# A change to a kernel

A Trainium2 kernel in raw Bass for eight cores. Each change is traced through the code before it is run; then its result is given, and at the end why.

## The inputs

From the reference program:

~~~python
kernel_name = 'mk_recurrent_d1_jaxref_1024_4f5734'
def setup_inputs(seed: int = 0):
    np.random.seed(seed)
    _w = jnp.asarray
    def _L0_attn_setup():
        import jax, jax.numpy as jnp
        import numpy as np
        B, S, D, H = (4, 4096, 1024, 16)
        DH = D // H
        key = jax.random.key(seed)
        ks = jax.random.split(key, 6)
        std = 0.02
        return {'hidden_states': jax.random.normal(ks[0], (B, S, D), jnp.float32), 'Wq': jax.random.normal(ks[1], (D, D), jnp.float32) * std, 'bq': jnp.zeros((D,), jnp.float32), 'Wqa': jax.random.normal(ks[2], (D, H), jnp.float32) * std, 'bqa': jnp.zeros((H,), jnp.float32), 'Wk': jax.random.normal(ks[3], (D, D), jnp.float32) * std, 'bk': jnp.zeros((D,), jnp.float32), 'Wka': jax.random.normal(ks[4], (D, H), jnp.float32) * std, 'bka': jnp.zeros((H,), jnp.float32), 'Wt': jax.random.normal(ks[5], (D, D), jnp.float32) * std, 'bt': jnp.zeros((D,), jnp.float32)}
    _L0_attn_in = _L0_attn_setup()
    def _L0_ffn_setup():
        import jax, jax.numpy as jnp
        import numpy as np
        import math
        BETA = 0.9
        THRESHOLD = 1.0
        NUM_STEPS = 5
        ALPHA = 2.0
        @jax.custom_vjp
        def spike_fn(u):
            return (u > 0).astype(u.dtype)
        def _spike_fwd(u):
            return (spike_fn(u), u)
        def _spike_bwd(u, g):
            s = jnp.pi / 2.0 * ALPHA * u
            return (g * (ALPHA / 2.0) / (1.0 + s * s),)
        spike_fn.defvjp(_spike_fwd, _spike_bwd)
        key = jax.random.key(seed)
        k1, k2, k3 = jax.random.split(key, 3)
        n_embd = 1024
        x = jax.random.normal(k1, (4, 2048, n_embd), dtype=jnp.float32)
        W_fc = jax.random.normal(k2, (4 * n_embd, n_embd), dtype=jnp.float32) / math.sqrt(n_embd)
        W_proj = jax.random.normal(k3, (n_embd, 4 * n_embd), dtype=jnp.float32) / math.sqrt(4 * n_embd)
        return {'x': x, 'W_fc': W_fc, 'W_proj': W_proj}
    _L0_ffn_in = _L0_ffn_setup()
    _d = {
        "L0_attn_hidden_states": _L0_attn_in["hidden_states"],
        "L0_attn_Wq": _L0_attn_in["Wq"],
        "L0_attn_bq": _L0_attn_in["bq"],
        "L0_attn_Wqa": _L0_attn_in["Wqa"],
        "L0_attn_bqa": _L0_attn_in["bqa"],
        "L0_attn_Wk": _L0_attn_in["Wk"],
        "L0_attn_bk": _L0_attn_in["bk"],
        "L0_attn_Wka": _L0_attn_in["Wka"],
        "L0_attn_bka": _L0_attn_in["bka"],
        "L0_attn_Wt": _L0_attn_in["Wt"],
        "L0_attn_bt": _L0_attn_in["bt"],
        "L0_ffn_W_fc": _L0_ffn_in["W_fc"],
        "L0_ffn_W_proj": _L0_ffn_in["W_proj"],
    }
    _x0 = _d["L0_attn_hidden_states"]
    _d["L0_attn_hidden_states"] = jax.random.normal(jax.random.fold_in(jax.random.key(seed), 1), (8, 4096, 1024), dtype=_x0.dtype)
    del _x0
    return _d
~~~

## The kernel

This version passes the check below. Parts that the changes do not touch are left out, as marked.

~~~python
import numpy as np
import ml_dtypes
from contextlib import ExitStack
import concourse.bass as bass
import concourse.mybir as mybir
from concourse.bass_utils import run_bass_kernel_spmd
F32 = mybir.dt.float32
BF16 = mybir.dt.bfloat16
AF = mybir.ActivationFunctionType
ALU = mybir.AluOpType
AX = mybir.AxisListType
S, D, H, DH, CH = 4096, 1024, 16, 64, 8
# ... lines 13 to 15 left out
for _ in range(5):
    _a = _a * 0.9 + 1.0
TAUS = [c / _a for c in (1.0, 1.9, 2.81, 3.71, 4.439)]
NB, T0 = 16, 256
NT = 32
NJ = 32
G0 = 2 * NJ
NG = NB * NJ
LAG = 3
DIRECT = 26
NSTG = 8
# ... lines 27 to 41 stand in the diff
M0 = SK0 + 67
FB = M0 + 39
BN_AT = {prep_slot(m) + t: 2 * m + t for m in range(4, NB) for t in range(2)}
RSTD_AT = {prep_slot(m) + 1 + t: 2 * m + t for m in range(4, NB) for t in range(2)}
NORM_AT = {prep_slot(m) + 2 + t: 2 * m + t for m in range(4, NB) for t in range(2)}
TR_AT = {prep_slot(m) + 5 + cp: (m, cp) for m in range(4, NB) for cp in range(4)}
XT_STORE_AT = {prep_slot(m) + 4: m for m in range(4, NB)}
XN_STORE_AT = {prep_slot(m) + 9: m for m in range(4, NB)}
WQ_AT = {64: (0, 3), 68: (3, 6), 72: (6, 8)}
WK_AT = {WK0 + 3 * i: 8 + i for i in range(8)}
BN1_AT = {2: 4, 4: 5, 12: 6, 14: 7}
NORM1_AT = {6: 4, 7: 5, 17: 6, 18: 7}
FIRST_ORDER = (2, 3, 0, 1)
# ... lines 55 to 72 stand in the diff
    return [f"{t}_{n}" for n in names]
PET = counts(["wqa", "rowq", "bcq"] + stage("q", ["mt", "bc", "den", "ptr"] + [f"ex{f}" for f in range(CH)])
             + ["wkb", "rowk", "bck"] + stage("k", ["mt", "bc", "den", "ptr"] + [f"ex{f}" for f in range(CH)]))
TTS = [f"tt{f}{nh}" for f in range(CH) for nh in range(2)]
DVT = counts(["wqa", "rowq", "bcq"] + stage("q", ["rm", "mx", "dg", "sub", "rd", "ptt", "pbf0", "pbf1"] + TTS + ["sum", "b"])
             + ["wb", "wkb", "rowk", "bck"]
             + stage("k", ["rm", "mx", "dg", "sub", "rd", "ptt", "pbf0", "pbf1"] + TTS + ["sum", "b", "pk"]))
ACT_T = counts(["q_exp", "k_exp"])
def build_nc():
    nc = bass.Bass("TRN2", target_bir_lowering=False)
    x_d = nc.dram_tensor("x", [S, D], F32, kind="ExternalInput")
# ... lines 84 to 91 left out
    xn_d = nc.dram_tensor("xn_scratch", [NB, 128, CH * T0], BF16, kind="Internal")
    xtm_d = nc.dram_tensor("xtm_scratch", [NB, 128, 2 * D], BF16, kind="Internal")
# ... lines 94 to 99 left out
    with ExitStack() as ctx:
# ... lines 101 to 103 left out
        HR = e(nc.sbuf_tensor("HR", [128, 16384], BF16))
        XNF = e(nc.sbuf_tensor("XNF", [128, 4096], BF16))
        XNP = e(nc.sbuf_tensor("XNP", [128, 2048], BF16))
        XT = e(nc.sbuf_tensor("XT", [128, 2048], BF16))
        XS = e(nc.sbuf_tensor("XS", [128, 1024], F32))
        X = e(nc.sbuf_tensor("X", [128, 2048], F32))
        YS = e(nc.sbuf_tensor("YS", [128, 2048], F32))
# ... lines 111 to 113 left out
        I128 = e(nc.sbuf_tensor("I128", [128, 128], BF16))
        WAB = e(nc.sbuf_tensor("WAB", [128, 256], BF16))
        WXA = e(nc.sbuf_tensor("WXA", [128, 128], BF16))
        ONES = e(nc.sbuf_tensor("ONES", [128, 128], BF16))
        SMF = e(nc.sbuf_tensor("SMF", [128, 96], F32))
        SMB = e(nc.sbuf_tensor("SMB", [128, 104], BF16))
        PS = [e(nc.psum_tensor(f"PS{i}", [128, 512], F32)) for i in range(8)]
        sem = {n: e(nc.semaphore(n)) for n in DMA_SEMS + ENG_SEMS}
# ... lines 122 to 130 left out
        XTF = XT[:].bitcast(F32)
        XNPF = XNP[:].bitcast(F32)
        XNF512 = XNF[:].rearrange("p (b c t) -> p c b t", b=2, c=CH)
        XB = X[:].bitcast(BF16)
        XSB = XS[:].bitcast(BF16)
# ... lines 136 to 138 left out
        BCB, RM = SMB[:, 0:24], SMB[:, 24:40]
        DIAG, ROWA, BAB = SMB[0:16, 40:56], SMB[0:1, 56:72], SMB[0:1, 72:104]
        WA, WB = WAB[:, 0:128], WAB[:, 128:256]
        EM = XB[0:16, 0:1024]
        PBF = XB[0:16, 1024:2048]
        ENT = XB[:, 2048:2560]
# ... lines 145 to 147 left out
        CROW = XSB[0:1, 0:1024]
# ... lines 149 to 151 left out
        def ind(t, k):
            i = 5 * (t - 30) + k
            return AB1[:, i * 1024:(i + 1) * 1024]
        XTM = [XT[:, 0:1024], XT[:, 1024:2048], XNP[:, 0:1024], XNP[:, 1024:2048],
               XSB[:, 0:1024], XSB[:, 1024:2048]]
        STG1 = [AB2F[:, 8192 + i * 1024:8192 + (i + 1) * 1024] for i in range(8)]
        STG2 = [YS[:, 0:1024], YS[:, 1024:2048], CNTF, XS[:], X[:, 0:1024], X[:, 1024:2048], XTF, XNPF]
# ... lines 159 to 163 left out
        def h_slot(j):
            return HR[:, j * 512:(j + 1) * 512]
        def y_slot(t):
            return YS[:, t * 1024:(t + 1) * 1024] if t < 2 else HRF[:, 4096 + (t - 2) * 1024:5120 + (t - 2) * 1024]
        def prep_x(gt):
            return YS[:, (gt - 2) * 1024:(gt - 1) * 1024] if gt in (2, 3) else x_slot(gt)
        def x_slot(t):
            return X[:, (t % 2) * 1024:(t % 2) * 1024 + 1024]
        def xt_slot(gt):
            return (XNP if gt // 2 == 1 else XT)[:, (gt % 2) * 1024:(gt % 2) * 1024 + 1024]
        def xnf(b):
# ... lines 175 to 180 stand in the diff
            return H2[:, (g % 4) * 256:(g % 4) * 256 + 256]
        def cnt_slot(t):
            return CNT[:, (t % 2) * 1024:(t % 2) * 1024 + 1024]
        def stat(gt, i, n=1):
            return LNS[:, (gt % 2) * 16 + i:(gt % 2) * 16 + i + n]
        def pkw_slot(eb):
            return XT if eb % 2 == 0 else XNP
        def final_xn(m):
            return HR[:, (m % 2) * 2048:(m % 2) * 2048 + 2048]
        def final_cnt(t):
            return HR[:, 4096 + (t % 2) * 1024:4096 + (t % 2) * 1024 + 1024]
        def gate(t):
            return (XT if t % 2 == 0 else XNP)[:].bitcast(F32)
        def sync_prog(sp):
            def load_x(gt):
                if gt in (8, 9):
                    sp.wait_ge(sem["wcast"], 32 + 28 + gt - 8 + 1)
                elif gt >= 4:
                    sp.wait_ge(sem["norm"], gt - 3 if gt < 6 else gt - 1)
                sp.dma_start(prep_x(gt), x_d[gt * 128:(gt + 1) * 128, :]).then_inc(
                    sem[f"x{gt if gt < 4 else gt % 2}"], 16)
            def load_xtm(p, t):
                n = 32 * p + t
                if t == 0:
                    if p == 0:
                        sp.wait_ge(sem["st_xn"], 16 * (NB - 4))
                        sp.wait_ge(sem["st_xt"], 16 * (NB - 4))
                        sp.wait_ge(sem["qsc"], NB)
                        sp.wait_ge(sem["tr"], 4 * NB)
                    else:
                        sp.wait_ge(sem["ksc"], NB)
                i, c = xtm_use(p, t)
                if t >= 6:
                    sp.wait_ge(sem["pool"], n - 5)
                sp.dma_start(XTM[i], xtm_d[t // 2][:, (t % 2) * 1024:(t % 2) * 1024 + 1024]).then_inc(
                    sem[f"lp{i}"], 16)
            for gt in range(4):
                load_x(gt)
                if gt == 1:
                    sp.dma_start(I128[:], I128_d.ap()).then_inc(sem["li"], 16)
            for i in range(32):
# ... lines 222 to 227 left out
                    sp.dma_start(CNTF[0:1, 256:288], ba_d.ap()).then_inc(sem["lc"], 16)
                if i in (7, 8, 16, 17):
                    load_x(i - 3 if i < 9 else i - 10)
            for i in range(32):
                sp.wait_ge(sem["wcast"], 32 + i - 7)
                if i < 2:
                    sp.wait_ge(sem["norm"], 4)
                elif i == 2:
                    sp.wait_ge(sem["bias"], 5)
                elif i in (4, 5):
# ... lines 238 to 255 stand in the diff
                if g in WQ_AT:
                    for i in range(*WQ_AT[g]):
                        if i >= 3:
                            sp.wait_ge(sem["wqc"], i - 2)
                        elif i < 2:
                            sp.wait_ge(sem["ymm"], NJ)
                        else:
                            sp.wait_ge(sem["wcast"], 32 + 28)
                        sp.dma_start(STGQ[i % 3], WqkT_d[i]).then_inc(sem[f"lw{i % 3}"], 16)
# ... lines 265 to 281 stand in the diff
                    sp.dma_start(EM, MASK_d.ap()).then_inc(sem["le"], 16)
                for p, s0 in ((0, SQ0), (1, SK0)):
                    if s0 + 1 <= g < s0 + 33:
                        load_xtm(p, g - s0 - 1)
                if g + 5 in KSC_AT:
                    m = KSC_AT[g + 5]
                    if m < 2:
                        sp.wait_ge(sem["pool"], 32)
                    else:
                        sp.wait_ge(sem["ksc"], m - 1)
                    sp.dma_start(kxn(m), xn_d[m]).then_inc(sem[f"lk{m % 2}"], 16)
                if g in (M0 - 9, M0 + 0, M0 + 9, M0 + 18):
# ... lines 294 to 298 left out
                    sp.dma_start(X[:], Wt_d[eb]).then_inc(sem["lwt"], 16)
# ... lines 300 to 304 left out
            for nh in range(2):
                sp.wait_ge(sem["tadd_p"], 1)
                sp.dma_start(out_d[30 * 128:31 * 128, nh * 512:(nh + 1) * 512],
                             x_slot(30)[:, nh * 512:(nh + 1) * 512]).then_inc(sem["sot"], 16)
            for nh in range(2):
                sp.wait_ge(sem["tadd_d"], nh + 1)
# ... lines 311 to 313 left out
        def load_final(sp, t):
# ... lines 315 to 317 left out
            if t % 2 == 0:
                if t >= 4:
                    sp.wait_ge(sem["fmm"], 2 * (t - 2))
                sp.dma_start(final_xn(t // 2), xn_d[t // 2]).then_inc(sem[f"lx{(t // 2) % 2}"], 16)
            if t < DIRECT:
                if t >= 2:
                    sp.wait_ge(sem["fsilu"], t - 1)
# ... lines 325 to 332 left out
        def pool_prog(po):
            def xt_store(m):
                po.wait_ge(sem["norm"], 2 * m + 2)
                if m > 4:
                    po.wait_ge(sem["st_xt"], 16 * (m - 4))
                po.dma_start(xtm_d[m], XT[:]).then_inc(sem["st_xt"], 16)
            def xn_store(m):
                po.wait_ge(sem["trev"], 4 * m + 4)
                if m > 4:
                    po.wait_ge(sem["st_xn"], 16 * (m - 4))
                po.dma_start(xn_d[m], xn_out(m)).then_inc(sem["st_xn"], 16)
            def first_cnt_store(p):
                t = FIRST_ORDER[p]
                po.wait_ge(sem["spk"], 5 * (p + 1))
                po.dma_start(cnt_d[t], cnt_slot(t)).then_inc(sem[f"st_cnt{t % 2}"], 16)
            def cnt_store(b, t):
                po.wait_ge(sem["spk"], 10 * b + 5 * (t + 1))
                po.dma_start(cnt_d[2 * b + t], cnt_slot(t)).then_inc(sem[f"st_cnt{t}"], 16)
            def out_store(t):
                po.wait_ge(sem["fadd"], t + 1)
                po.dma_start(out_d[t * 128:(t + 1) * 128, :], x_slot(t)).then_inc(sem[f"so{t % 2}"], 16)
            for i in range(32):
                po.wait_ge(sem[f"w{i % 8}"], 16 * (i // 8 + 1))
                po.tensor_copy(fc_dst(i), STG1[i % 8]).then_inc(sem["wcast"], 1)
            for i in range(32):
                po.wait_ge(sem[f"w{i % 8}"], 16 * (4 + i // 8 + 1))
                po.tensor_copy(pr_dst(i), STG2[i % 8]).then_inc(sem["wcast"], 1)
            for g in range(G0, NG):
                b, j = g // NJ, g % NJ
                if g - 3 in WQ_AT:
                    for i in range(*WQ_AT[g - 3]):
                        if i == 0:
                            po.wait_ge(sem["ymm"], NJ)
                        po.wait_ge(sem[f"lw{i % 3}"], 16 * (i // 3 + 1))
                        po.tensor_copy(HR[:, i * 1024:(i + 1) * 1024], STGQ[i % 3]).then_inc(sem["wqc"], 1)
                if g - 3 in WK_AT:
                    i = WK_AT[g - 3]
                    if i == 8:
                        po.wait_ge(sem["spk"], 10)
                    po.wait_ge(sem["lw2"], 16 * (i - 5))
                    po.tensor_copy(HR[:, i * 1024:(i + 1) * 1024], XS[:]).then_inc(sem["wqc"], 1)
                if g in XT_STORE_AT:
                    xt_store(XT_STORE_AT[g])
                if g in XN_STORE_AT:
                    xn_store(XN_STORE_AT[g])
                if g in CNT1_AT:
                    first_cnt_store(CNT1_AT[g])
                if 3 <= b <= DIRECT // 2 and j in (16, 26):
# ... lines 381 to 394 stand in the diff
            po.wait_ge(sem["so0"], 16 * (NT // 2 - 1))
            po.wait_ge(sem["so1"], 16 * (NT // 2 - 1))
        def pe_prog(pe):
            def transposes(m, cp):
                n = 4 * m + cp
                bank = PS[6 + cp % 2 if m < 4 else 7]
                if cp == 0:
                    pe.wait_ge(sem["norm"], 2 * m + 2)
                if n == 16:
                    pe.wait_ge(sem["yev_d"], 4)
                if m < 4 and n >= 2:
                    pe.wait_ge(sem["trev"], n - 1)
                if m >= 4:
                    pe.wait_ge(sem["trev"], n)
                for ci in range(2):
                    c = 2 * cp + ci
                    for t in range(2):
                        ins = pe.matmul(bank[:, ci * 256 + t * 128:ci * 256 + (t + 1) * 128],
                                        xt_slot(2 * m + t)[:, c * 128:(c + 1) * 128], I128[:], start=True, stop=True)
                ins.then_inc(sem["tr"], 1)
# ... lines 415 to 417 left out
            def first_hmm(j):
                pe.wait_ge(sem["wcast"], 4 * (j // 4) + 4)
                if j == 0:
                    pe.wait_ge(sem["trev"], 8)
                if j >= 2:
                    pe.wait_ge(sem["relu"], j - 1)
                for c in range(CH):
                    ins = pe.matmul(PS[4 + j % 2][:], fc_cols(j, c), XNF512[:, c], start=(c == 0), stop=(c == 7))
                ins.then_inc(sem["hmm"], 1)
            def first_ymm(j):
                pe.wait_ge(sem["wcast"], 32 + j + 1)
                pe.wait_ge(sem["sqr"], j + 1)
                if j == 0:
                    pe.wait_ge(sem["relu"], NJ)
                    pe.wait_ge(sem["trev"], 16)
                for t in (2, 0, 1, 3):
                    for nh in range(2):
                        ins = pe.matmul(PS[2 * t + nh][:], h_slot(j)[:, t * 128:(t + 1) * 128],
                                        AB2[:, j * 1024 + nh * 512:j * 1024 + (nh + 1) * 512],
                                        start=(j == 0), stop=(j == NJ - 1))
                    if j == NJ - 1 and t != 3:
                        ins.then_inc(sem["y0"], 1)
                ins.then_inc(sem["ymm"], 1)
            def hmm(b, j):
                g = b * NJ + j
                if j == 0:
                    pe.wait_ge(sem[f"lf{b % 2}"], 16 * (b // 2))
                if g >= G0 + 2:
                    pe.wait_ge(sem["relu"], g - NJ - 1)
                else:
                    pe.wait_ge(sem["yev_d" if j else "yev_a"], 1)
                for c in range(CH):
                    ins = pe.matmul(PS[4 + j % 2][:, 0:256], fc_cols(j, c),
                                    xnf(b)[:, c * 256:(c + 1) * 256], start=(c == 0), stop=(c == 7))
                ins.then_inc(sem["hmm"], 1)
            def ymm(g):
# ... lines 454 to 456 left out
                for t in range(2):
                    for nh in range(2):
                        if j == 0:
                            pe.wait_ge(sem["yev_d" if nh else "yev_a"], 2 + t if b == 2 else 2 * b - 1 + t)
                        ins = pe.matmul(PS[2 * t + nh][:], h2[:, t * 128:(t + 1) * 128],
                                        AB2[:, j * 1024 + nh * 512:j * 1024 + (nh + 1) * 512],
                                        start=(j == 0), stop=(j == NJ - 1))
                ins.then_inc(sem["ymm"], 1)
            def weight_scores(wbase, acol, dc):
                for fc in range(CH):
                    w = wbase + fc * 1024 + dc * 128
                    ins = pe.matmul(PS[6][:, dc * 16:(dc + 1) * 16], HR[:, w:w + 128],
                                    WAB[:, acol + fc * 16:acol + (fc + 1) * 16], start=(fc == 0), stop=(fc == 7))
                return ins
# ... lines 471 to 474 left out
                pe.matmul(PS[6][0:1, 128:144], ONES[0:1, 0:1], BAB[0:1, brow:brow + 16],
                          start=False, stop=True).then_inc(sem["pet"], 1)
            def bias_spread(p):
                pe.wait_ge(sem["dvt"], DVT["row" + p])
                pe.matmul(PS[6][:, 144:160], ONES[0:1, :], ROWA, start=True, stop=True).then_inc(sem["pet"], 1)
            def scores(bank, xn):
                for t in range(2):
                    o = PS[bank][:, t * 16:(t + 1) * 16]
                    for c in range(CH):
                        ins = pe.matmul(o, xn[:, c * 256 + t * 128:c * 256 + t * 128 + 128],
# ... lines 485 to 496 stand in the diff
                if m >= 2:
                    pe.wait_ge(sem["ksev"], m - 1)
                scores(6 + m % 2, kxn(m)).then_inc(sem["ksc"], 1)
            def soft_max(p):
                pe.wait_ge(sem["dvt"], DVT[p + "_rm"])
                pe.matmul(PS[6][0:16, 0:128], RM, I128[:], start=True, stop=True).then_inc(sem["pet"], 1)
            def soft_spread(p):
                pe.wait_ge(sem["dvt"], DVT[p + "_dg"])
                pe.matmul(PS[6][:, 128:144], ONES[0:16, :], DIAG, start=True, stop=True).then_inc(sem["pet"], 1)
            def soft_den(p):
                pe.wait_ge(sem["act"], ACT_T[p + "_exp"])
                if p == "q":
                    pe.wait_ge(sem["trev"], 4 * NB)
                for t in range(NT):
                    ins = pe.matmul(PS[7][0:16, 0:1], ENT[:, t * 16:(t + 1) * 16], ONES[:, 0:1],
                                    start=(t == 0), stop=(t == NT - 1))
                ins.then_inc(sem["pet"], 1)
            def pool_tile(p, t):
# ... lines 515 to 518 left out
                for c in range(CH):
                    ins = pe.matmul(PS[6][:, c * 16:(c + 1) * 16], XTM[i][:, c * 128:(c + 1) * 128],
                                    ENT[:, t * 16:(t + 1) * 16], start=(t == 0 and c == 0),
                                    stop=(t == NT - 1 and c == 7))
                ins.then_inc(sem["pool"], 1)
            def pool_turn(p):
                pe.wait_ge(sem["dvt"], DVT[p + "_ptt"])
                for c in range(CH):
                    ins = pe.matmul(PS[6 + c // 4][0:16, (c % 4) * 128:(c % 4) * 128 + 128],
                                    WXA[:, c * 16:(c + 1) * 16], I128[:], start=True, stop=True)
                ins.then_inc(sem["pet"], 1)
            def expand(p, fc):
                if fc == 0:
                    pe.wait_ge(sem["dvt"], DVT[p + "_pbf1"])
                    pe.wait_ge(sem["le"], 16)
                else:
                    pe.wait_ge(sem["dvt"], DVT[f"{p}_tt{fc - 1}1"])
                for nh in range(2):
                    ins = pe.matmul(PS[6 + nh][:], EM[:, fc * 128:(fc + 1) * 128],
                                    PBF[:, nh * 512:(nh + 1) * 512], start=True, stop=True)
                ins.then_inc(sem["pet"], 1)
            def m_unit(u):
# ... lines 541 to 546 left out
                if i < 8:
# ... lines 548 to 551 left out
                    for e2 in range(2):
                        w = (2 * eb + e2) * 1024 + i * 128
                        ins = pe.matmul(o[:, e2 * 128:(e2 + 1) * 128], HR[:, w:w + 128], I128[:],
                                        start=False, stop=(e2 == 1))
                else:
# ... lines 557 to 559 left out
                    for e2 in range(2):
                        for bc in (0, 16):
                            col = bc + 2 * eb + e2
                            ins = pe.matmul(o[:, e2 * 128:(e2 + 1) * 128], BCB[:, col:col + 1], I128[:],
                                            start=False, stop=(e2 == 1 and bc == 16))
                ins.then_inc(sem["mmu"], 1)
            def final(k):
                t, nh = k // 2, k % 2
                bank = PS[6 + nh if k < 62 else 4 + nh]
                if k < 2:
                    pe.wait_ge(sem["cbev"], 2)
                elif k < 62:
                    pe.wait_ge(sem["fsum"], k - 1)
                else:
                    pe.wait_ge(sem["relu"], NC)
                if k % 4 == 0:
                    pe.wait_ge(sem[f"lx{(k // 4) % 2}"], 16 * (k // 8 + 1))
                xn = final_xn(t // 2)
                for c in range(CH):
                    ins = pe.matmul(bank[:], xn[:, c * 256 + (t % 2) * 128:c * 256 + (t % 2) * 128 + 128],
                              HR[:, 8192 + c * 1024 + nh * 512:8192 + c * 1024 + nh * 512 + 512],
                              start=(c == 0), stop=(c == 7 and k < 60))
                if k >= 60:
                    pe.wait_ge(sem["crow"], 1)
                    ins = pe.matmul(bank[:], ONES[0:1, :], CROW2[:, nh * 512:(nh + 1) * 512], start=False, stop=True)
# ... lines 585 to 594 stand in the diff
                        if k == 4:
                            ins.then_inc(sem["csum"], 1)
            def bias_row():
                pe.wait_ge(sem["mev"], 36)
                for nh in range(2):
                    pe.matmul(PS[6 + nh][:], ONES[0:1, :], CROW[:, nh * 512:(nh + 1) * 512],
                              start=True, stop=True).then_inc(sem["cbm"], 1)
            pe.wait_ge(sem["li"], 16)
            for m in range(2):
                for cp in range(4):
                    transposes(m, cp)
            for j in range(NJ):
                first_hmm(j)
                if j in TR1_AT:
                    transposes(*TR1_AT[j])
            for j in range(NJ):
                first_ymm(j)
            for g in range(G0, NG):
                b, j = g // NJ, g % NJ
# ... lines 614 to 629 stand in the diff
                if g in QSC_AT:
                    q_scores(QSC_AT[g])
                for p, s0 in (("q", SQ0), ("k", SK0)):
                    if g == s0 + 1:
                        soft_max(p)
                    if g == s0 + 2:
                        soft_spread(p)
                    if g == s0 + 5:
                        soft_den(p)
                    if s0 + 7 <= g < s0 + 39:
                        pool_tile(p, g - s0 - 7)
# ... lines 641 to 644 left out
                if WKB0 <= g < WKB0 + 4:
                    if g == WKB0:
                        pe.wait_ge(sem["wqc"], 16)
                        pe.wait_ge(sem["dvt"], DVT["wb"])
                    weight_scores(8192, 128, 2 * (g - WKB0))
                    ins = weight_scores(8192, 128, 2 * (g - WKB0) + 1)
                    if g == WKB0 + 3:
                        ins.then_inc(sem["pet"], 1)
                        bias_scores(8, 128, 16)
                if g in KSC_AT:
                    k_scores(KSC_AT[g])
                if g in M_AT:
                    m_unit(M_AT[g])
                if g == M0 + 37:
                    bias_row()
                if g in FINAL_AT:
                    final(FINAL_AT[g])
                if g >= G0 + LAG:
# ... lines 663 to 670 stand in the diff
            def rstd(gt):
                ac.wait_ge(sem["bn"], 3 * gt + 3)
                ac.activation(stat(gt, 14), stat(gt, 13), AF.Ln, bias=CEPS).then_inc(sem["rstd"], 1)
                ac.wait_ge(sem["rstd"], 2 * gt + 1)
                ac.activation(stat(gt, 15), stat(gt, 14), AF.Exp, scale=-0.5).then_inc(sem["rstd"], 1)
# ... lines 676 to 698 stand in the diff
                        ac.wait_ge(sem["y0"], i + 1)
                    else:
                        ac.wait_ge(sem["ymm"], NJ)
                    ac.copy(y_slot(t)[:, 0:512], PS[2 * t][:]).then_inc(sem["yev_a"], 1)
            def y_evac(b):
                ac.wait_ge(sem["ymm"], NJ * b)
                ac.wait_ge(sem["spk"], 10 * b)
                for t in range(2):
                    ac.copy(YS[:, t * 1024:t * 1024 + 512], PS[2 * t][:]).then_inc(sem["yev_a"], 1)
            def soft_exp(p):
                ac.wait_ge(sem["dvt"], DVT[p + "_sub"])
# ... lines 710 to 724 left out
            def silu(t):
# ... lines 726 to 733 left out
                else:
                    ac.wait_ge(sem["fadd"], t - 1)
                ac.activation(gate(t), src, AF.Silu, scale=0.2).then_inc(sem["fsilu"], 1)
            ac.wait_ge(sem["bias"], 1)
            for gt in range(4):
                rstd(gt)
            for m in range(2):
                for cp in range(4):
                    tr_evac(m, cp)
            first_store(0)
            for j in range(NJ):
                if j >= 2:
                    ac.wait_ge(sem["sqr"], j - 1)
# ... lines 747 to 753 stand in the diff
                if j in TR1_AT:
                    tr_evac(*TR1_AT[j])
                if j in (13, 24):
                    first_store(2 if j == 13 else 3)
            first_y_evac()
            for g in range(G0, NG):
                b, j = g // NJ, g % NJ
                ac.wait_ge(sem["sqr"], g - NJ - 1)
                ac.wait_ge(sem["hmm"], g - NJ + 1)
                ac.activation(RB[:, (g % 2) * 256:(g % 2) * 256 + 256], PS[4 + j % 2][:, 0:256],
                              AF.Relu).then_inc(sem["relu"], 1)
# ... lines 765 to 770 left out
                if g == SQ0 + 3:
# ... lines 772 to 780 left out
                if g == NG - NJ + 6:
                    ac.wait_ge(sem["hmm"], NC - NJ)
                    ac.copy(CROW2, CB[0:1, :]).then_inc(sem["crow"], 1)
            y_evac(NB - 1)
            for t in (30, 31):
                ac.wait_ge(sem["fadd"], t - 1)
                for nh in range(2):
                    ac.wait_ge(sem["csum"], 2 * (t - 30) + nh + 1)
                    ac.activation(gate(t)[:, nh * 512:(nh + 1) * 512], PS[2 * (t - 30) + nh][:], AF.Silu,
                                  scale=0.2).then_inc(sem["tsilu"], 1)
        def dve_prog(ve):
            def ln_stats(gt):
                ve.wait_ge(sem[f"x{gt if gt < 4 else gt % 2}"], 16 if gt < 4 else 16 * (gt // 2))
                if gt >= 2:
                    ve.wait_ge(sem["norm"], gt - 1)
                for hf in range(2):
                    ve.bn_stats(stat(gt, 6 * hf, 6), prep_x(gt)[:, hf * 512:(hf + 1) * 512]).then_inc(sem["bn"], 1)
                ve.wait_ge(sem["bn"], 3 * gt + 2)
                ve.bn_aggr(stat(gt, 12, 2), stat(gt, 0, 12)).then_inc(sem["bn"], 1)
            def ln_norm(gt):
                m, t = gt // 2, gt % 2
                ve.wait_ge(sem["rstd"], 2 * gt + 2)
# ... lines 803 to 809 stand in the diff
                        ve.wait_ge(sem["wcast"], NPIECE - 1)
                ve.tensor_scalar(xt_slot(gt), prep_x(gt), stat(gt, 12), stat(gt, 15),
                                 ALU.subtract, ALU.mult).then_inc(sem["norm"], 1)
            def first_y_evac():
                for i, t in enumerate((2, 0, 1, 3)):
                    if t != 3:
                        ve.wait_ge(sem["y0"], i + 1)
                    else:
                        ve.wait_ge(sem["ymm"], NJ)
                    ve.tensor_copy(y_slot(t)[:, 512:1024], PS[2 * t + 1][:]).then_inc(sem["yev_d"], 1)
            def y_evac(b):
                ve.wait_ge(sem["ymm"], NJ * b)
                ve.wait_ge(sem["spk"], 10 * b)
                for t in range(2):
                    ve.tensor_copy(YS[:, t * 1024 + 512:(t + 1) * 1024], PS[2 * t + 1][:]).then_inc(sem["yev_d"], 1)
            def first_spike(i):
# ... lines 826 to 828 left out
                if k == 0:
                    if p == 0:
                        ve.wait_ge(sem["yev_a"], 4)
                        ve.wait_ge(sem["yev_d"], 4)
                    if p >= 2:
                        ve.wait_ge(sem[f"st_cnt{t % 2}"], 16)
                    ve.tensor_scalar(cs, yt, TAUS[0], None, ALU.is_gt).then_inc(sem["spk"], 1)
                else:
                    ve.wait_ge(sem["spk"], i)
                    ve.scalar_tensor_tensor(cs, yt, TAUS[k], cs, ALU.is_gt, ALU.add).then_inc(sem["spk"], 1)
            def spike(b, i):
                t, k = i // 5, i % 5
                yt, cs = YS[:, t * 1024:(t + 1) * 1024], cnt_slot(t)
                if k == 0:
                    ve.wait_ge(sem["yev_a"], 2 * b + t + 1)
                    ve.wait_ge(sem["yev_d"], 2 * b + t + 1)
                    if 2 * b > DIRECT:
                        ve.wait_ge(sem["fsilu"], 2 * b + t - 1)
                    else:
                        ve.wait_ge(sem[f"st_cnt{t}"], 16 * b)
                    ve.tensor_scalar(cs, yt, TAUS[0], None, ALU.is_gt).then_inc(sem["spk"], 1)
                else:
                    ve.wait_ge(sem["spk"], 10 * b + i)
                    ve.scalar_tensor_tensor(cs, yt, TAUS[k], cs, ALU.is_gt, ALU.add).then_inc(sem["spk"], 1)
# ... lines 853 to 864 left out
            def soft_rowmax(p):
                ve.wait_ge(sem[p + "sev"], NB)
# ... lines 867 to 909 left out
            def scale_wt(eb, fc):
                if fc == 0:
                    ve.wait_ge(sem["lwt"], 16 * (eb + 1))
# ... lines 913 to 918 left out
            def final_mul(k):
                t, nh = k // 2, k % 2
                ve.wait_ge(sem["fmm"], k + 1)
# ... lines 922 to 924 left out
                if k >= 2:
                    ve.wait_ge(sem["fmul"], k - 1)
                half = slice(nh * 512, (nh + 1) * 512)
                ve.tensor_add(FT[:, half], PS[6 + nh if k < 62 else 4 + nh][:], CB[:, half]).then_inc(sem["fsum"], 1)
                ve.wait_ge(sem["fsilu"], t + 1)
                ve.wait_ge(sem["fsum"], k + 1)
                g = gate(t)[:, half]
                ve.tensor_mul(g, FT[:, half], g).then_inc(sem["fmul"], 1)
            def final_add(t):
                ve.wait_ge(sem["fmul"], 2 * t + 2)
                ve.wait_ge(sem[f"xf{t % 2}"], 16 * (t // 2 + 1))
                ve.tensor_add(x_slot(t), gate(t), x_slot(t)).then_inc(sem["fadd"], 1)
# ... lines 937 to 950 left out
            for j in range(NJ):
                ve.wait_ge(sem["relu"], j + 1)
# ... lines 953 to 959 left out
            for g in range(G0, NG):
# ... lines 961 to 963 left out
                ve.wait_ge(sem["relu"], g - NJ + 1)
                rr = RB[:, (g % 2) * 256:(g % 2) * 256 + 256]
                ve.tensor_mul(h2_slot(g), rr, rr).then_inc(sem["sqr"], 1)
                if b > 2 and j == LAG - 1:
                    y_evac(b - 1)
                if g in SPIKE1_AT:
                    first_spike(SPIKE1_AT[g])
                if g in BN_AT:
                    ln_stats(BN_AT[g])
                if g in NORM_AT:
                    ln_norm(NORM_AT[g])
                if 2 < b <= DIRECT // 2 and j % 2 == 1 and 5 <= j < 25:
# ... lines 976 to 989 stand in the diff
                    if g == s0:
                        soft_rowmax(p)
                    if g == s0 + 1:
                        soft_colmax(p)
                    if g == s0 + 2:
                        soft_sub(p)
                    if g == s0 + 6:
                        soft_rden(p)
                    if g == s0 + 39:
                        pool_out(p)
# ... lines 1000 to 1014 left out
                    scores_out(m, 6 + m % 2).then_inc(sem["ksev"], 1)
                for eb in range(4):
                    if M0 + 9 * eb - 5 <= g < M0 + 9 * eb - 1:
                        scale_wt(eb, 2 * (g - M0 - 9 * eb + 5))
                        scale_wt(eb, 2 * (g - M0 - 9 * eb + 5) + 1)
                if g in FINAL_AT and FINAL_AT[g] < 60:
                    final_mul(FINAL_AT[g])
                    if FINAL_AT[g] % 2 == 1:
                        final_add(FINAL_AT[g] // 2)
            y_evac(NB - 1)
            ve.wait_ge(sem["hmm"], NC)
# ... lines 1026 to 1034 stand in the diff
                    ve.wait_ge(sem["tsilu"], 2 * (t - 30) + nh + 1)
                    g = gate(t)[:, nh * 512:(nh + 1) * 512]
                    ve.tensor_mul(g, PS[6 + nh if t == 30 else 4 + nh][:], g).then_inc(sem["tmul"], 1)
            ve.wait_ge(sem["xf1"], 16 * (NT // 2))
            for nh in range(2):
                ve.wait_ge(sem["tmul"], 3 + nh)
                xt = x_slot(31)[:, nh * 512:(nh + 1) * 512]
                ve.tensor_add(xt, gate(31)[:, nh * 512:(nh + 1) * 512], xt).then_inc(sem["tadd_d"], 1)
        block.sync(sync_prog)
        block.tensor(pe_prog)
        block.scalar(act_prog)
# ... lines 1046 to 1075 left out
~~~

## The check

Each version is built for the chip and then run in the instruction-level simulator with its race detector on. The run must end, and the outputs must be finite and agree with the reference within bounds. A version can fail by a data race, a semaphore race, a deadlock, NaN or inf, wrong values, a read of memory that it has not written, or a refusal by the build. The simulator fills memory that was never written with NaN and refuses most reads of bytes that still belong to an earlier tile.

## Change 1, to the kernel above

~~~diff
--- before.py
+++ after.py
@@ -27,15 +27,14 @@
 NPIECE = 64
 NC = NG - NJ
 def prep_slot(m):
-    return 82 + 7 * (m - 4)
+    return 88 + 8 * (m - 4)
 def final_slot(k):
     if k < 56:
         return FB + (3 * k) // 2
-    return 497 + 2 * (k - 56) if k < 60 else 506 + 2 * (k - 60)
-WQA0 = 80
-WK0 = 82
-QSC0 = 118
-SQ0 = QSC0 + 63
+    return 497 + 2 * (k - 56)
+WQA0 = 78
+WK0 = 98
+SQ0 = prep_slot(15) + 13
 WKB0 = SQ0 + 61
 KSC0 = SQ0 + 68
 SK0 = KSC0 + 32
@@ -55,18 +54,19 @@
 SPIKE1_AT = {G0 + 2 + i + i // 2: i for i in range(20)}
 CNT1_AT = {G0 + 4 + (5 * p + 4) * 3 // 2: p for p in range(4)}
 TR1_AT = {9: (2, 0), 10: (2, 1), 11: (2, 2), 12: (2, 3), 20: (3, 0), 21: (3, 1), 22: (3, 2), 23: (3, 3)}
-QSC_AT = {QSC0 + 4 * m: m for m in range(NB)}
+QSC_ORDER = (2, 3, 0, 1) + tuple(range(4, NB))
+QSC_AT = {88: 2, 90: 3, 92: 0, 97: 1} | {prep_slot(m) + 10: m for m in range(4, NB)}
 KSC_AT = {KSC0 + 2 * m: m for m in range(NB)}
 M_AT = {M0 + u: u for u in range(36)}
-FINAL_AT = {final_slot(k): k for k in range(62)}
+FINAL_AT = {final_slot(k): k for k in range(60)}
 SILU_AT = {final_slot(2 * t) - (2 if t < 28 else 3): t for t in range(30)}
 DMA_SEMS = (["li", "lc", "x0", "x1", "x2", "x3"] + [f"w{i}" for i in range(NSTG)]
-            + ["lw0", "lw1", "lw2", "lq", "le", "lk0", "lk1", "lwt", "lf0", "lf1", "st_fn", "st_ft", "st_xn", "st_xt"]
+            + ["lw0", "lw1", "lw2", "lq", "le", "lk0", "lk1", "lwt", "lf0", "lf1", "st_f0", "st_f1", "st_f2", "st_f3", "st_xn", "st_xt"]
             + [f"lp{i}" for i in range(6)]
             + ["st_cnt0", "st_cnt1", "xf0", "xf1", "cr0", "cr1", "lx0", "lx1", "so0", "so1", "sot"])
 ENG_SEMS = ["wcast", "bias", "bn", "rstd", "norm", "tr", "trev", "wqc", "qsc", "qsev", "ksc", "ksev", "pool",
             "hmm", "relu", "sqr", "ymm", "y0", "yev_a", "yev_d", "spk", "pkw", "mmu", "mev", "cbm", "cbev", "pet", "dvt", "act",
-            "crow", "ind_d", "ind_p", "csum", "tsilu", "tmul", "tadd_d", "tadd_p", "fmm", "fsum", "fsilu", "fmul", "fadd"]
+            "crow", "ind", "csum", "tsilu", "tmul", "tadd_d", "tadd_p", "fmm", "fsum", "fsilu", "fmul", "fadd"]
 def counts(names):
     return {n: i + 1 for i, n in enumerate(names)}
 def stage(t, names):
@@ -175,6 +175,10 @@
             return XNF[:, (b % 2) * 2048:(b % 2) * 2048 + 2048]
         def xn_out(m):
             return xnf(m) if m < 2 else XNP[:]
+        def qxn(m):
+            if m < 2:
+                return XSB
+            return xnf(m) if m < 4 else XNP[:]
         def kxn(m):
             return XSB if m % 2 == 0 else XNP[:]
         def h2_slot(g):
@@ -238,18 +242,22 @@
                     sp.wait_ge(sem["norm"], 8)
                 elif i == 6:
                     sp.wait_ge(sem["tr"], 16)
-                    sp.wait_ge(sem["st_ft"], 16 * 4)
+                    sp.wait_ge(sem["st_f3"], 32)
                 elif i == 7:
-                    sp.wait_ge(sem["st_fn"], 16 * 4)
+                    sp.wait_ge(sem["st_f3"], 32)
                 sp.dma_start(STG2[i % 8], Wpr_d[i]).then_inc(sem[f"w{i % 8}"], 16)
                 if i in (16, 17):
                     sp.wait_ge(sem["hmm"], NJ)
+                    sp.wait_ge(sem[f"st_f{i - 16}"], 32)
+                    sp.wait_ge(sem[f"st_f{i - 14}"], 32)
                     sp.dma_start(xnf(i - 14), xn_d[i - 14]).then_inc(sem[f"lf{i % 2}"], 16)
             for g in range(G0 - 7, NG):
                 b, j = g // NJ, g % NJ
                 if j == 20 and 3 <= b < NB - 1:
                     sp.wait_ge(sem["st_xn"], 16 * (b - 2))
                     sp.wait_ge(sem["hmm"], NJ * (b - 1))
+                    if b < 5:
+                        sp.wait_ge(sem["qsc"], b - 2)
                     sp.dma_start(xnf(b + 1), xn_d[b + 1]).then_inc(sem[f"lf{(b + 1) % 2}"], 16)
                 if g + 7 in BN_AT:
                     load_x(BN_AT[g + 7])
@@ -265,17 +273,16 @@
                 if g in WK_AT:
                     i = WK_AT[g]
                     sp.wait_ge(sem["wqc"], i)
+                    if i == 8:
+                        sp.wait_ge(sem["qsc"], 4)
                     sp.dma_start(XS[:], WqkT_d[i]).then_inc(sem["lw2"], 16)
-                if g + 4 in QSC_AT:
-                    m = QSC_AT[g + 4]
+                if g in (76, 92):
+                    m = 0 if g == 76 else 1
                     if m == 0:
-                        sp.wait_ge(sem["wqc"], 16)
+                        sp.wait_ge(sem["wqc"], 8)
                     else:
-                        sp.wait_ge(sem["qsc"], m)
-                    if m < 4:
-                        sp.wait_ge(sem["st_fn"], 16 * (m + 1))
-                    else:
-                        sp.wait_ge(sem["st_xn"], 16 * (m - 3))
+                        sp.wait_ge(sem["qsc"], 3)
+                    sp.wait_ge(sem["st_f0" if m == 0 else "st_f1"], 32)
                     sp.dma_start(XSB, xn_d[m]).then_inc(sem["lq"], 16)
                 if g == SQ0 - 4:
                     sp.wait_ge(sem["norm"], NT)
@@ -381,14 +388,6 @@
                     cnt_store(b - 1, (j - 16) // 10)
                 if g - 1 in FINAL_AT and FINAL_AT[g - 1] % 2 == 1 and FINAL_AT[g - 1] < 60:
                     out_store(FINAL_AT[g - 1] // 2)
-            po.wait_ge(sem["relu"], NC)
-            po.wait_ge(sem["hmm"], NC)
-            for t in (30, 31):
-                po.wait_ge(sem["yev_a"], 2 * NB - 3 + t - 28)
-                po.wait_ge(sem["yev_d"], 2 * NB - 3 + t - 28)
-                for k in (3, 4):
-                    po.tensor_scalar(ind(t, k), YS[:, (t - 30) * 1024:(t - 29) * 1024], TAUS[k], None,
-                                     ALU.is_gt).then_inc(sem["ind_p"], 1)
             po.wait_ge(sem["tmul"], 2)
             po.wait_ge(sem["xf0"], 16 * (NT // 2))
             po.tensor_tensor(x_slot(30), x_slot(30), gate(30), ALU.add).then_inc(sem["tadd_p"], 1)
@@ -485,12 +484,17 @@
                                         WXA[:, c * 16:(c + 1) * 16], start=(c == 0), stop=(c == 7))
                 return ins
             def q_scores(m):
-                pe.wait_ge(sem["lq"], 16 * (m + 1))
-                if m == 0:
+                if m < 2:
+                    pe.wait_ge(sem["lq"], 16 * (m + 1))
+                elif m < 4:
+                    pe.wait_ge(sem[f"lf{m % 2}"], 16)
+                else:
+                    pe.wait_ge(sem["trev"], 4 * m + 4)
+                if m == 2:
                     pe.wait_ge(sem["dvt"], DVT["bcq"])
                 else:
-                    pe.wait_ge(sem["qsev"], m)
-                scores(6, XSB).then_inc(sem["qsc"], 1)
+                    pe.wait_ge(sem["qsev"], QSC_ORDER.index(m))
+                scores(6, qxn(m)).then_inc(sem["qsc"], 1)
             def k_scores(m):
                 pe.wait_ge(sem[f"lk{m % 2}"], 16 * (m // 2 + 1))
                 pe.wait_ge(sem["dvt"], DVT["bck"])
@@ -585,10 +589,7 @@
                 ins.then_inc(sem["fmm"], 1)
             def count_sum(t):
                 for k in range(5):
-                    if k < 3:
-                        pe.wait_ge(sem["ind_d"], 3 * (t - 30) + k + 1)
-                    else:
-                        pe.wait_ge(sem["ind_p"], 2 * (t - 30) + k - 2)
+                    pe.wait_ge(sem["ind"], 5 * (t - 30) + k + 1)
                     for nh in range(2):
                         ins = pe.matmul(PS[2 * (t - 30) + nh][:], I128[:], ind(t, k)[:, nh * 512:(nh + 1) * 512],
                                         start=(k == 0), stop=(k == 4))
@@ -614,16 +615,17 @@
                 hmm(b, j)
                 if g in TR_AT:
                     transposes(*TR_AT[g])
-                if WQA0 <= g < WQA0 + 8:
+                if WQA0 <= g < WQA0 + 4:
                     if g == WQA0:
                         pe.wait_ge(sem["wqc"], 8)
                         pe.wait_ge(sem["bias"], 5)
                         pe.wait_ge(sem["yev_a"], 4)
-                    ins = weight_scores(0, 0, g - WQA0)
-                    if g == WQA0 + 7:
+                    weight_scores(0, 0, 2 * (g - WQA0))
+                    ins = weight_scores(0, 0, 2 * (g - WQA0) + 1)
+                    if g == WQA0 + 3:
                         ins.then_inc(sem["pet"], 1)
                         bias_scores(0, 0, 0)
-                if g == WQA0 + 10:
+                if g == WQA0 + 7:
                     bias_spread("q")
                 if g == WKB0 + 5:
                     bias_spread("k")
@@ -663,8 +665,8 @@
                     ymm(g - LAG)
             for g in range(NG - LAG, NG):
                 ymm(g)
-            final(62)
-            final(63)
+            for k in range(60, 64):
+                final(k)
             count_sum(30)
             count_sum(31)
         def act_prog(ac):
@@ -676,23 +678,21 @@
             def tr_evac(m, cp):
                 ac.wait_ge(sem["tr"], 4 * m + cp + 1)
                 if m == 2 and cp == 0:
-                    ac.wait_ge(sem["st_ft"], 16 * 2)
+                    ac.wait_ge(sem["st_f1"], 32)
                 if 3 <= m <= 4 and cp == 0:
-                    ac.wait_ge(sem["st_fn"], 16 * m)
+                    ac.wait_ge(sem[f"st_f{m - 1}"], 32)
                 if m > 4 and cp == 0:
                     ac.wait_ge(sem["st_xn"], 16 * (m - 4))
+                    ac.wait_ge(sem["qsc"], m)
                 if m == 4 and cp == 0:
                     ac.wait_ge(sem["wcast"], NPIECE)
                 ac.copy(xn_out(m)[:, cp * 512:(cp + 1) * 512],
                         PS[6 + cp % 2 if m < 4 else 7][:]).then_inc(sem["trev"], 1)
             def first_store(m):
-                if m > 0:
-                    ac.wait_ge(sem["st_fn"], 16 * m)
-                    ac.wait_ge(sem["st_ft"], 16 * m)
                 ac.wait_ge(sem["norm"], 2 * m + 2)
                 ac.wait_ge(sem["trev"], 4 * m + 4)
-                ac.dma_start(xtm_d[m], (XNP if m == 1 else XT)[:]).then_inc(sem["st_ft"], 16)
-                ac.dma_start(xn_d[m], xn_out(m)).then_inc(sem["st_fn"], 16)
+                ac.dma_start(xtm_d[m], (XNP if m == 1 else XT)[:]).then_inc(sem[f"st_f{m}"], 16)
+                ac.dma_start(xn_d[m], xn_out(m)).then_inc(sem[f"st_f{m}"], 16)
             def first_y_evac():
                 for i, t in enumerate((2, 0, 1, 3)):
                     if t != 3:
@@ -747,7 +747,7 @@
                 ac.wait_ge(sem["hmm"], j + 1)
                 ac.activation(RBH[:, (j % 2) * 512:(j % 2) * 512 + 512], PS[4 + j % 2][:],
                               AF.Relu).then_inc(sem["relu"], 1)
-                if j == 6:
+                if j == 2:
                     first_store(1)
                 if j - 1 in BN1_AT:
                     rstd(BN1_AT[j - 1])
@@ -803,7 +803,7 @@
                 if m >= 2 and t == 0:
                     ve.wait_ge(sem["tr"], 4 if m == 2 else 4 * m)
                     if m <= 4:
-                        ve.wait_ge(sem["st_ft"], 16 if m == 2 else 16 * m)
+                        ve.wait_ge(sem[f"st_f{0 if m == 2 else m - 1}"], 32)
                     else:
                         ve.wait_ge(sem["st_xt"], 16 * (m - 4))
                     if m == 4:
@@ -976,14 +976,14 @@
                     spike(b - 1, (j - 5) // 2)
                 if b > DIRECT // 2 and 4 <= j < 14:
                     spike(b - 1, j - 4)
-                if g == WQA0 + 8:
+                if g == WQA0 + 5:
                     weight_scores_out("q")
-                if g == WQA0 + 10:
+                if g == WQA0 + 7:
                     bias_spread_out("q")
                 if g - 1 in QSC_AT:
                     m = QSC_AT[g - 1]
-                    ve.wait_ge(sem["qsc"], m + 1)
-                    if m == 0:
+                    ve.wait_ge(sem["qsc"], QSC_ORDER.index(m) + 1)
+                    if m == 2:
                         ve.wait_ge(sem["dvt"], DVT["bcq"])
                     scores_out(m, 6).then_inc(sem["qsev"], 1)
                 for p, s0 in (("q", SQ0), ("k", SK0)):
@@ -1026,9 +1026,9 @@
             for t in (30, 31):
                 ve.wait_ge(sem["yev_a"], 2 * NB - 3 + t - 28)
                 ve.wait_ge(sem["yev_d"], 2 * NB - 3 + t - 28)
-                for k in range(3):
+                for k in range(5):
                     ve.tensor_scalar(ind(t, k), YS[:, (t - 30) * 1024:(t - 29) * 1024], TAUS[k], None,
-                                     ALU.is_gt).then_inc(sem["ind_d"], 1)
+                                     ALU.is_gt).then_inc(sem["ind"], 1)
             for t in (30, 31):
                 for nh in range(2):
                     ve.wait_ge(sem["fmm"], 2 * t + nh + 1)
~~~

### Trace

1. The hunks, in order:
   - Schedule constants: `prep_slot` gives 88, 96, ..., 176. WQA0=78, WK0=98, SQ0=189, WKB0=250, KSC0=257, SK0=289, M0=356, FB=395. `final_slot` loses its tail.
   - `QSC_AT` = 88:2, 90:3, 92:0, 97:1, 98:4, 106:5, ..., 186:15. `FINAL_AT` holds k<60. `st_fn`/`st_ft` become `st_f0..3`, and `ind_d`/`ind_p` become `ind`.
   - `qxn`: XSB for m<2, the XNF halves for m=2,3, XNP after that.
   - Sync: waits on `st_f*`, `qsc` guards on the XNF reload, a `qsc` guard on XS, and XSB loads only at g=76 and 92.
   - Pool: its two indicator passes are removed.
   - Tensor: `q_scores` waits, `count_sum` waits, two weight scores per slot, finals 60..63 in the tail.
   - Scalar: store semaphores, a `qsc` wait in `tr_evac`, `first_store(1)` at j=2.
   - Vector: `st_f*` in `ln_norm`, weight-score slots, `QSC_ORDER` in the read-out, all five indicators.

2. Store semaphores. `first_store(m)` issues two DMAs, each adding 16 to `st_f{m}`, and every wait asks for 32. The Trainium skill's page "DMA: Bandwidth & Descriptors" says that only the full count means all data landed. Here 32 is both full counts, so no partial sum can meet the wait.

3. Does `st_f3 >= 32` at i=6,7 replace the old all-stores wait?
   - XT holds m=0,2,3. `ln_norm` waits `st_f0` before m=2 and `st_f2` before m=3. `first_store(3)` waits `norm` 8, so `st_f3` follows both.
   - XNP holds xt of m=1, then xn of m=2 and 3. `tr_evac(2,0)` waits `st_f1` and `tr_evac(3,0)` waits `st_f2`. Both precede `first_store(3)` on the Scalar queue.
   - Piece i=6 also waits `tr` 16. The replacement covers every reader.

4. Is an XNF half reloaded while its store runs? `xnf(2)` overlays `xnf(0)`; i=16 waits `hmm` 32, `st_f0` and `st_f2`. i=17 waits `st_f1` and `st_f3`. Both the old bytes and the DRAM source are covered.

   `first_store(1)` at j=2 needs `norm` 4 and `trev` 8, both reached before the loop.

5. XNF as q input. `q_scores(2)` waits `lf0` 16 and `q_scores(3)` waits `lf1` 16.
   - The next write to the even half is at b=3, g=116. It waits `hmm` 64 and `qsc` 1, and the first score is m=2.
   - The odd half at b=4, g=148, waits `hmm` 96 and `qsc` 2, which is m=3.
   - `st_xn` 16 and 32 cover xn_d[4] and xn_d[5]. The order (2,3,0,1) matches these counts.

6. XSB for m=0 and 1. g=76 waits `wqc` 8, reached on Pool at g=75 (pieces 6,7), and `st_f0` 32. `q_scores(0)` at 92 waits `lq` 16 and `qsev` 2, which Vector gives at g=91.
   - The load at Sync g=92 waits `qsc` 3, so m=0 has been read. `q_scores(1)` at 97 waits `lq` 32 and `qsev` 3 (Vector g=93).
   - The first WK load at 98 waits `qsc` 4, so m=1 has been read. Pool then waits `lw2` 48: pieces 2, 5 and 8 make 48.

7. Can Sync's new blocking form a cycle?
   - Sync g=89 and 90 wait `norm` 9 and 10, made by Vector at 90 and 91 from tiles loaded at Sync 81 and 82.
   - Sync 92 waits Tensor 92, which needs Vector 91 and the g=76 load.
   - Sync 97 waits `norm` 11, made at Vector 98. That needs `tr` 20 (Tensor 96) and `st_xt` 16 (Pool 92). Tensor 97 needs only the load issued at Sync 92.
   - Sync 98 waits `norm` 12 (Vector 99) and then `qsc` 4.
   No edge points back.

8. XNP as q input, m>=4. `q_scores(4)` at 98 waits `trev` 20 and `qsev` 4. `tr_evac(5,0)` waits `st_xn` 16 and `qsc` 5; the fifth score is m=4.
   - Last trip: transposes of m=15 at 181..184, store at 185, score at 186. Score m=15 waits `qsev` 15, and `soft_rowmax` at 189 waits 16.
   - Transposes use PS[7] and scores use PS[6], so there is no shared bank.
   - The exact Scalar slot of `tr_evac` is left out, but `hmm(g)` is issued before `q_scores` in each Tensor slot, so Scalar can still advance.

9. Weight scores. At g=78..81 columns dc=0..7 of PS[6] are written after `wqc` 8, `bias` 5 and `yev_a` 4, which frees PS[6]. Vector reads at 83, Tensor spreads at 85, and Vector takes that at 85. `q_scores(2)` at 88 waits `DVT["bcq"]`. The `pet` order wqa, rowq, bcq is kept.

   The destination of `scores_out` is left out, so its earlier first write (g=89) cannot be checked.

10. XS after the last WK cast. Piece 15 is loaded at Sync g=119 after `wqc` 15, and Pool reads XS at g=122. The next writer is `load_xtm(0,4)` at g=194 into XSB, assuming the left-out `xtm_use` cycles the six buffers. Which line orders that write after the read?
    - The old score load waited `wqc` 16, and that wait is gone. Tensor waits `wqc` 16 only at 250.
    - `load_xtm(0,0)` at g=190 waits `st_xn` 192. That count needs `xn_store(15)`, issued by Pool at g=185, after the cast in Pool's stream.
    - This path passes through Pool program order and a DMA that Pool generates itself. The Trainium skill's "GPSIMD Engine Reference" says that each core takes instruction N+1 only after its own share of N, but that consecutive Pool instructions are not a barrier between cores.
    - So the path is in order per core and not a full completion wait. Eight `xn_store` DMAs (m=8..15), each held by waits on Vector or Scalar work, are completed in between, some 60 slots. This stays a weak edge: ordered in practice, not by a direct semaphore.

11. Tail finals. `final(60)` waits `fsum` 59 and `final(61)` waits `fsum` 60; the last `final_mul` is k=59 at g=503, giving 60. `lx1` must reach 128, and `crow` comes at 486. Banks 6,7 are free after those sums, and 62,63 use banks 4,5 after `relu` NC. The lines that trigger the t=30 load are left out.

12. Indicators. Vector waits `hmm` NC, so AB1 is no longer read, then `yev_a` and `yev_d`, and writes k=0..4 per tile. `ind` counts 1..10, matching `5 * (t - 30) + k + 1`. `count_sum` writes PS[0..3] only after the evacuations that precede `ind`. The operands match the existing Vector ones. Pool's addition still waits `tmul` 2 and `xf0`. Vector's indicator work comes before its wait on `fmm`, and Tensor's finals need none of it, so there is no cycle.

13. Downstream slots. Softmax, k scores and M units move with SQ0 by 8. `final_slot(55)` is 477, below 497. `silu(26)` at 471 precedes the block-14 spikes at 484, which wait `fsilu` 27. `cnt_store` of tile 25 comes at 442, long before its gate near 469.

14. The riskiest new access is XNP read by `q_scores(m)` and overwritten by the next `tr_evac`; `ac.wait_ge(sem["qsc"], m)` closes it. The main open concern is the lost `wqc` 16 edge before XSB is refilled, where the only order runs through Pool's stream and its stores. If that stream order is not accepted, a data race on XS would be met first. Everything else counted out, so a pass is forecast with moderate confidence.

Verdict before the run: it passes the check (chance of passing: 60 in 100).

### Result

The version deadlocked.

~~~text
DeadlockException: Deadlock detected!
simulate(): machine quiescent with 5 timeline(s) still parked — deadlock:
  Core 0: DVE waits for PE, PE waits for DVE.
  Core 0: DVE is stuck at I-12906 (EventSemaphore, just before kernel.py:824): ymm (Sem163) is 63 and must be >= 64. PE I-2160 (Matmult, kernel.py:460) would add 1, but comes 21 instructions after I-2139, where PE is stuck; 416 more instructions would add to it.
  Core 0: PE is stuck at I-2139 (EventSemaphore, just before kernel.py:483): qsev (Sem156) is 3 and must be >= 4. DVE I-12915 (TensorTensor, kernel.py:862) would add 1, but comes 9 instructions after I-12906, where DVE is stuck; 12 more instructions would add to it.
  Core 0: SP is stuck at I-327 (EventSemaphore, just before kernel.py:204): norm (Sem151) is 10 and must be >= 11. DVE I-12913 (TensorScalarPtr, kernel.py:811) would add 1, but comes 7 instructions after I-12906, where DVE is stuck; 21 more instructions would add to it.
  Core 0: PL is stuck at I-15568 (EventSemaphore, just before kernel.py:345): norm (Sem151) is 10 and must be >= 12. DVE I-12913 (TensorScalarPtr, kernel.py:811) would add 1, but comes 7 instructions after I-12906, where DVE is stuck; 21 more instructions would add to it.
  Core 0: ACT is stuck at I-10904 (EventSemaphore, just before kernel.py:707): ymm (Sem163) is 63 and must be >= 64. PE I-2160 (Matmult, kernel.py:460) would add 1, but comes 21 instructions after I-2139, where PE is stuck; 416 more instructions would add to it.
~~~

## Trying a fix

Tensor has `qsev` 3 and needs 4: that is `q_scores(4)` at g=98, since `QSC_ORDER.index(4)` is 4. The fourth read-out is m=1, scored at 97 and read by Vector at 98. There, with b=3 and j=LAG-1, `y_evac(2)` comes first and waits `ymm` 64. That count is `ymm(95)`, which Tensor issues at 98 after `q_scores(4)`. So each waits for the other; Scalar, Sync and Pool follow. The new `97: 1` in `QSC_AT` set this off. The read-out of m=1 can be made to precede Vector's slot 98: scoring at 96 puts it at 97, leaving the other slots alone. Later scores are eight slots apart. Step 10's lost `wqc` 16 edge before XSB is refilled is mended too, in `load_xtm`.

~~~diff
--- before.py
+++ after.py
@@ -56,5 +56,5 @@
 TR1_AT = {9: (2, 0), 10: (2, 1), 11: (2, 2), 12: (2, 3), 20: (3, 0), 21: (3, 1), 22: (3, 2), 23: (3, 3)}
 QSC_ORDER = (2, 3, 0, 1) + tuple(range(4, NB))
-QSC_AT = {88: 2, 90: 3, 92: 0, 97: 1} | {prep_slot(m) + 10: m for m in range(4, NB)}
+QSC_AT = {88: 2, 90: 3, 92: 0, 96: 1} | {prep_slot(m) + 10: m for m in range(4, NB)}
 KSC_AT = {KSC0 + 2 * m: m for m in range(NB)}
 M_AT = {M0 + u: u for u in range(36)}
@@ -211,4 +211,5 @@
                         sp.wait_ge(sem["st_xt"], 16 * (NB - 4))
                         sp.wait_ge(sem["qsc"], NB)
+                        sp.wait_ge(sem["wqc"], 16)
                         sp.wait_ge(sem["tr"], 4 * NB)
                     else:
~~~

`q_scores(1)` at 96 needs the load issued at Sync 92 and `qsev` 3 from Vector 93. Vector 97 then gives `qsev` 4 before `y_evac(2)`, so Tensor 98 reaches `ymm(95)`. The added `wqc` 16 wait stands at Sync 190, long after the cast at Pool 122, so it closes no cycle. What remains is anything the deadlock hid: the left-out destination of `scores_out`, and the trigger of the tile 30 load. These keep the chance moderate. Chance of passing: 73 in 100.

The patched version passed the check.

The run confirms that the version with both hunks passes; it was not run on a chip. Scoring m=1 at 96 cures the cycle and keeps the change, giving up one slot between the XSB load at Sync 92 and the score. Scoring m=4 at 99, after `ymm(95)`, would also break it by the code's order. The `wqc` 16 wait restores a direct edge; no run tested it alone, so its need is not proven.

## Why change 1 failed

Each engine takes its stream in program order, and a semaphore wait holds everything behind it. The rule comes from the code's order and its waits: a wait can be met only if nothing ahead of its producer waits, directly or through other engines, for work behind the wait itself. In the passing kernel scores stood four slots apart (`QSC0 + 4 * m`), so each read-out came three slots before the next score. A chip would hang too: the skill page on hangs lists unsatisfiable waits as a cause.

The trace in hindsight. Step 8 held one end of the cycle and did not follow it: "`q_scores(4)` at 98 waits `trev` 20 and `qsev` 4". It never asked which Vector slot makes that count. Its comfort that `hmm(g)` precedes `q_scores` ignored that `ymm(g - LAG)` follows it.

Step 7 closed with "No edge points back". It listed what `norm` 11 at Vector 98 needs but left out `y_evac(b - 1)`, which stands before `ln_norm` in that slot and waits on Tensor's slot 98. Its line that Tensor 97 "needs only the load issued at Sync 92" was false too, though not the cause: `q_scores(1)` also waits `qsev` 3, as step 6 says. Walking Vector's printed slot 98 from top to bottom shows the cycle. Step 14's "Everything else counted out" was false for the same reason.

Step 10 rightly saw that the direct `wqc` 16 wait was gone before XSB is refilled. It was not what failed here. The patched version has the wait again, so whether the detector would object without it is not run.

To carry over. When a change moves work to new slots in hand-scheduled in-order engine streams, find for every wait in a moved piece the producer's slot and every wait that stands before it on that engine, in that slot first and then in the earlier ones. Pay most attention where two moved pieces stand in adjacent slots at a block boundary.
